# Last batch's tail: reordered overlap of the busiest expert's first two tiles with the final normalisation, gating and weight splitting on ScalarE, TensorE and VectorE

A Trainium2 kernel in raw Bass, reviewed for correctness before it was run.

## The reference

~~~python
import numpy as np
import jax
import jax.numpy as jnp
def _softmax(x, axis=-1):
    return jax.nn.softmax(x, axis=axis)
def _gelu(x):
    return jax.nn.gelu(x, approximate=True)
def _silu(x):
    return jax.nn.silu(x)
def _sigmoid(x):
    return jax.nn.sigmoid(x)
def _layernorm(x, axis=-1, eps=1e-05):
    m = jnp.mean(x, axis=axis, keepdims=True)
    v = jnp.var(x, axis=axis, keepdims=True)
    return (x - m) / jnp.sqrt(v + eps)
def _scatter_add(tgt, idx, src, axis=0):
    return tgt.at[idx].add(src)
def _segment_sum(src, seg, n):
    return jax.ops.segment_sum(src, seg, n)
kernel_name = 'mk_sandwich_d1_jaxref_r4_1c79d3'
def setup_inputs(seed: int=0):
    np.random.seed(seed)
    _w = jnp.asarray
    def _L0_attn_setup():
        import jax, jax.numpy as jnp
        import numpy as np
        DIM = 256
        HEADS = 1
        HDIM = DIM // HEADS
        INNER = 16
        B, L = (2, 1024)
        ROPE_BASE = 32.0
        def _apply_rope(x, pos, base):
            d = x.shape[-1]
            inv_freq = base ** (-jnp.arange(0, d, 2, dtype=jnp.float32) / d)
            ang = pos[:, None].astype(jnp.float32) * inv_freq
            emb = jnp.concatenate([ang, ang], axis=-1)
            cos = jnp.cos(emb)[None, :, None, :].astype(x.dtype)
            sin = jnp.sin(emb)[None, :, None, :].astype(x.dtype)
            x1, x2 = (x[..., :d // 2], x[..., d // 2:])
            rot = jnp.concatenate([-x2, x1], axis=-1)
            return x * cos + rot * sin
        key = jax.random.key(seed)
        ks = jax.random.split(key, 7)
        hidden_states = jax.random.normal(ks[0], (B, L, DIM), dtype=jnp.float32)
        Wq = jax.random.normal(ks[1], (DIM, DIM), dtype=jnp.float32) * 0.02
        Wk = jax.random.normal(ks[2], (DIM, DIM), dtype=jnp.float32) * 0.02
        fc1_w = jax.random.normal(ks[3], (INNER, 1), dtype=jnp.float32) * 0.1
        fc1_b = jax.random.normal(ks[4], (INNER,), dtype=jnp.float32) * 0.1
        fc2_w = jax.random.normal(ks[5], (DIM, INNER), dtype=jnp.float32) * 0.1
        fc2_b = jax.random.normal(ks[6], (DIM,), dtype=jnp.float32) * 0.1
        return {'hidden_states': hidden_states, 'Wq': Wq, 'Wk': Wk, 'fc1_w': fc1_w, 'fc1_b': fc1_b, 'fc2_w': fc2_w, 'fc2_b': fc2_b}
    _L0_attn_in = _L0_attn_setup()
    def _L0_ffn_setup():
        import jax, jax.numpy as jnp
        import numpy as np
        from jax import lax
        D = 256
        E = 8
        F = 1024
        TOP_K = 2
        key = jax.random.key(seed)
        ks = jax.random.split(key, 8)
        s = 0.02
        return {'x': jax.random.normal(ks[0], (4, 512, D), dtype=jnp.float32), 'gate_w': jax.random.normal(ks[1], (D, E), dtype=jnp.float32) * s, 'gate_b': jnp.zeros((E,), dtype=jnp.float32), 'w1': jax.random.normal(ks[2], (E, D, F), dtype=jnp.float32) * s, 'b1': jnp.zeros((E, F), dtype=jnp.float32), 'w2': jax.random.normal(ks[3], (E, F, D), dtype=jnp.float32) * s, 'b2': jnp.zeros((E, D), dtype=jnp.float32)}
    _L0_ffn_in = _L0_ffn_setup()
    _d = {'L0_attn_hidden_states': _L0_attn_in['hidden_states'], 'L0_attn_Wq': _L0_attn_in['Wq'], 'L0_attn_Wk': _L0_attn_in['Wk'], 'L0_attn_fc1_w': _L0_attn_in['fc1_w'], 'L0_attn_fc1_b': _L0_attn_in['fc1_b'], 'L0_attn_fc2_w': _L0_attn_in['fc2_w'], 'L0_attn_fc2_b': _L0_attn_in['fc2_b'], 'L0_ffn_gate_w': _L0_ffn_in['gate_w'], 'L0_ffn_gate_b': _L0_ffn_in['gate_b'], 'L0_ffn_w1': _L0_ffn_in['w1'], 'L0_ffn_b1': _L0_ffn_in['b1'], 'L0_ffn_w2': _L0_ffn_in['w2'], 'L0_ffn_b2': _L0_ffn_in['b2']}
    _x0 = _d['L0_attn_hidden_states']
    _d['L0_attn_hidden_states'] = jax.random.normal(jax.random.fold_in(jax.random.key(seed), 1), (4, 1024, 256), dtype=_x0.dtype)
    del _x0
    return _d
def reference(L0_attn_hidden_states, L0_attn_Wq, L0_attn_Wk, L0_attn_fc1_w, L0_attn_fc1_b, L0_attn_fc2_w, L0_attn_fc2_b, L0_ffn_gate_w, L0_ffn_gate_b, L0_ffn_w1, L0_ffn_b1, L0_ffn_w2, L0_ffn_b2):
    def _L0_attn_ref(hidden_states, Wq, Wk, fc1_w, fc1_b, fc2_w, fc2_b):
        import jax, jax.numpy as jnp
        import numpy as np
        DIM = 256
        HEADS = 1
        HDIM = DIM // HEADS
        INNER = 16
        B, L = (2, 1024)
        ROPE_BASE = 32.0
        def _apply_rope(x, pos, base):
            d = x.shape[-1]
            inv_freq = base ** (-jnp.arange(0, d, 2, dtype=jnp.float32) / d)
            ang = pos[:, None].astype(jnp.float32) * inv_freq
            emb = jnp.concatenate([ang, ang], axis=-1)
            cos = jnp.cos(emb)[None, :, None, :].astype(x.dtype)
            sin = jnp.sin(emb)[None, :, None, :].astype(x.dtype)
            x1, x2 = (x[..., :d // 2], x[..., d // 2:])
            rot = jnp.concatenate([-x2, x1], axis=-1)
            return x * cos + rot * sin
        b, l, _ = hidden_states.shape
        q = (hidden_states @ Wq.T).reshape(b, l, HEADS, HDIM).astype(jnp.bfloat16)
        k = (hidden_states @ Wk.T).reshape(b, l, HEADS, HDIM).astype(jnp.bfloat16)
        pos = jnp.arange(l)
        q = _apply_rope(q, pos, ROPE_BASE)
        k = _apply_rope(k, pos, ROPE_BASE)
        scores = jnp.einsum('bqhd,bkhd->bhqk', q.astype(jnp.float32), k.astype(jnp.float32)) / HDIM ** 0.5
        causal = jnp.tril(jnp.ones((l, l), dtype=bool))
        exp_qk = jnp.where(causal[None, None], jnp.exp(scores), 0.0)
        o = jnp.swapaxes(exp_qk.sum(axis=-1), 1, 2)
        o = jax.nn.relu(o @ fc1_w.T + fc1_b)
        return o @ fc2_w.T + fc2_b
    def _L0_ffn_ref(x, gate_w, gate_b, w1, b1, w2, b2):
        import jax, jax.numpy as jnp
        import numpy as np
        from jax import lax
        D = 256
        E = 8
        F = 1024
        TOP_K = 2
        B, S, _ = x.shape
        flat = x.reshape(-1, D)
        T = flat.shape[0]
        logits = flat @ gate_w + gate_b
        topv, topi = lax.top_k(logits, TOP_K)
        topw = jax.nn.softmax(topv.astype(jnp.float32), axis=-1).astype(x.dtype)
        routing = jnp.zeros_like(logits).at[jnp.arange(T)[:, None], topi].set(topw)
        def body(acc, params):
            W1e, b1e, W2e, b2e, we = params
            h = jax.nn.gelu(flat @ W1e + b1e, approximate=False)
            out = h @ W2e + b2e
            return (acc + out * we[:, None], None)
        init = jnp.zeros_like(flat)
        final, _ = lax.scan(body, init, (w1, b1, w2, b2, routing.T))
        return final.reshape(B, S, D)
    x = L0_attn_hidden_states
    x = x + _layernorm(_L0_attn_ref(_layernorm(x, axis=-1), L0_attn_Wq, L0_attn_Wk, L0_attn_fc1_w, L0_attn_fc1_b, L0_attn_fc2_w, L0_attn_fc2_b), axis=-1)
    x = x + _layernorm(_L0_ffn_ref(_layernorm(x, axis=-1), L0_ffn_gate_w, L0_ffn_gate_b, L0_ffn_w1, L0_ffn_b1, L0_ffn_w2, L0_ffn_b2), axis=-1)
    return x
_drawn_inputs = setup_inputs
def setup_inputs(seed=0):
    import zlib
    import numpy as np
    out = dict(_drawn_inputs(seed))
    spreads = {'L0_ffn_gate_b': (0.0, 0.1), 'L0_ffn_b1': (0.0, 0.1), 'L0_ffn_b2': (0.0, 0.1)}
    factors = {'L0_attn_Wq': 8.0, 'L0_attn_Wk': 8.0}
    for name, (base, spread) in spreads.items():
        noise = np.random.default_rng([zlib.crc32(name.encode()), seed]).standard_normal(out[name].shape)
        drawn = base * np.exp(spread * noise) if base else spread * noise
        out[name] = jnp.asarray(drawn.astype(out[name].dtype))
    for name, factor in factors.items():
        out[name] = (out[name] * factor).astype(out[name].dtype)
    return out
~~~

## The kernel before

This version passed the check below.

Parts that the change does not touch are left out, as marked.

~~~python
from contextlib import ExitStack
import numpy as np
import concourse.bass as bass
from concourse import mybir
F32 = mybir.dt.float32
F32R = mybir.dt.float32r
BF16 = mybir.dt.bfloat16
I32 = mybir.dt.int32
U32 = mybir.dt.uint32
ALU = mybir.AluOpType
ACT = mybir.ActivationFunctionType
AX_X = mybir.AxisListType.X
P = 128
EPS = 1e-5
RSQRT_MAGIC = float(0x5F3759DF)
MASKED = -1e30
B, L, D = 4, 1024, 256
NT = B * L
KC = D // P
TB = L // P
TT = NT // P
INNER = 16
HK = INNER + 1
HID = 64
NE, F = 8, 1024
FC = F // P
TM = 256
TPE = NT // TM
MAXG = 2 * NT // TM + NE
AHEAD = 2
SG = 4
SPLITS = 4
WQ = FC * D // SPLITS
STEPS = TT // SG
DONE_STEPS = (B - 1) * TB // SG
REGION = NT + TM
XW = D + 4
ONE = 1
NP = NE + 2
C_END, C_TILES, C_ROW = 0, NE, NE + NP
ID_AT, NEXT_AT = 11, 14
WORD_MAX = (1 << 17) - 1
TAB = 64 + TPE
C_ALL = C_ROW + TAB
BATCH_SENT = 2 * TB * 16
SP_ENDS = 4
END_SENT = NE * 16
SEND_FIRST = (6, 8, 11)
BURST = 4
RSQRT_LINKS = 8
HALF = 0.5 * (1.0 - 3.05e-4)
LN1_LINKS = RSQRT_LINKS
ROPE_LINKS = 3
HID_LINKS = 3
MID_LINKS = RSQRT_LINKS + 1 + RSQRT_LINKS
SQUARED = TB // 2
ROUTE_LINKS = 11
# ... lines 58 to 88 left out
def build(nc, x_in, wqT, wkT, fc1_w, fc1_b, fc2_wT, fc2_b, low_rows, gate_w, gate_b, w1, b1T, w2, b2,
# ... lines 90 to 92 left out
    sorted_x = nc.dram_tensor("sorted_x", [NE * REGION, XW], F32).ap()
    sum_y = nc.dram_tensor("sum_y", [NT + TM, D], F32).ap()
    with ExitStack() as ctx:
        def sb(name, shape, dt, c=ctx):
            return c.enter_context(nc.sbuf_tensor(name, shape, dt))
        def sem(name, c=ctx):
            return c.enter_context(nc.semaphore(name))
# ... lines 100 to 130 left out
        def load_first(sp, e, par):
            sp.dma_start(w_stage[par][:, 0, :].rearrange("p (k f) -> p k f", k=KC),
                         w1[bass.ds(e, 1), :, :].rearrange("e (k p) f -> p (e k) f", p=P)
                         ).then_inc(weights_in[par][0], 16)
        def load_second(sp, e, par):
            sp.dma_start(w_stage[par][:, 1, :].rearrange("p (c d) -> p c d", c=FC),
                         w2[bass.ds(e, 1), :, :].rearrange("e (c p) d -> p (e c) d", p=P)
                         ).then_inc(weights_in[par][1], 16)
        def send_rows(pool, c, which):
            rows = xrow_last if c == B - 1 else xrows[:, c * TB:(c + 1) * TB, :]
            for i in which:
                at = c % 2 * 2 * TB + i
                pool.indirect_dma_start(
                    out=sorted_x, out_offset=bass.IndirectOffsetOnAxis(ap=slot_i[:, at:at + 1], axis=0),
                    in_=rows[:, i % TB, :], in_offset=None).then_inc(rows_sent, 16)
        def high_piece(act, e, par, i, q):
            act.activation(w_hi[par][:, i, q * WQ:(q + 1) * WQ], w_stage[par][:, i, q * WQ:(q + 1) * WQ],
                           ACT.Copy).then_inc(w_hi_ready[i], 1)
        def low_piece(dve, e, par, i, q):
            piece = slice(q * WQ, (q + 1) * WQ)
            dve.wait_ge(w_hi_ready[i], e * SPLITS + q + 1)
            low = dve.tensor_tensor(w_lo[par][:, i, piece], w_stage[par][:, i, piece],
                                    w_hi[par][:, i, piece].bitcast(F32), ALU.subtract)
# ... lines 154 to 161 left out
        with ExitStack() as actx:
            def sa(name, shape, dt):
                return sb(name, shape, dt, actx)
            def pa(name, shape, dt):
                return actx.enter_context(nc.psum_tensor(name, shape, dt))
# ... lines 167 to 261 left out
        with ExitStack() as ectx:
            def se(name, shape, dt):
                return sb(name, shape, dt, ectx)
            def pe_sum(name, shape, dt):
                return ectx.enter_context(nc.psum_tensor(name, shape, dt))
# ... lines 267 to 369 left out
        CONSTS = 6 + 12
        TAG_LINKS = 2
# ... lines 372 to 384 left out
        def lower_rows(dve, g, turned):
            dve.wait_ge(xeT_hi_ready, g + 1)
            dve.tensor_tensor(xeT_lo[:], turned, xeT_hi[:].bitcast(F32), ALU.subtract).then_inc(xeT_ready, 1)
        def save_tag(dve, g):
            dve.wait_ge(tile_in, 16 * (g + 1))
# ... lines 390 to 491 left out
        def _(act):
# ... lines 493 to 500 left out
            def turn_hi(b):
                act.wait_ge(projected, b * 8)
                for n in range(2 * KC):
                    h, k = n // KC, n % KC
                    act.wait_ge(xn_turned, b * 4 + n + 1)
                    act.activation(xT_hi[:, k, h * 512:(h + 1) * 512], pT[:, n % 2, :],
                                   ACT.Copy).then_inc(xT_hi_ready, 1)
            def take_qk(b, roped_before, split_from=8):
                act.wait_ge(roped, 2 * roped_before)
                for n in range(8):
                    h, i, m = n // 4, (n // 2) % 2, n % 2
                    act.wait_ge(projected, b * 8 + n + 1)
                    act.activation(qk[:, i, m, h * 512:(h + 1) * 512], pP[:, n % 2, :],
                                   ACT.Copy).then_inc(qk_ready, 1)
                    if b > 0 and n in (1, 2):
                        square(b - 1, range(2 * n - 2, 2 * n))
                    if split_from <= n < split_from + 3:
                        piece = n - split_from
                        if piece == 0:
                            act.wait_ge(weights_in[0][0], 16)
                        high_piece(act, 0, 0, 0, piece)
                    if b > 0 and n in (6, 7):
                        norm_high(b - 1, range(4 + 2 * (n - 6), 6 + 2 * (n - 6)))
            def square(c, tiles):
                for t in tiles:
                    act.wait_ge(attn_added, c * TB + t + 1)
                    act.activation(probs[:, t * D:(t + 1) * D], x_all[:, c * TB + t, :], ACT.Square,
                                   bias=minus_mean[:, c * TB + t:c * TB + t + 1],
                                   accum_out=squares[:, t:t + 1]).then_inc(squared, 1)
            def norm_high(c, tiles, last=False):
                act.wait_ge(x3_stats, c + 1)
                for t in tiles:
                    out = xrow_last[:, t, 0:D] if last else xrows[:, c * TB + t, 0:D]
                    act.activation(out, x_all[:, c * TB + t, :], ACT.Identity,
                                   bias=mshift[:, t:t + 1],
                                   scale=mrstd[:, 1, t:t + 1]).then_inc(x3_ready, 1)
            def take_x3T(c):
                for h in range(2):
                    for k in range(KC):
                        act.wait_ge(x3_turned, c * 4 + KC * h + k + 1)
                        act.activation(x3T[:, k, h * 512:(h + 1) * 512], pT[:, k, :],
                                       ACT.Copy).then_inc(x3T_ready, 1)
            def take_logits(c, h):
                act.wait_ge(logits_done, c)
                act.wait_ge(logitsT_done, c * 2 + h + 1)
                act.activation(logitsT[:, h, :], pLogT[:, h, :], ACT.Identity,
                               bias=gateb[:, 0:1]).then_inc(logitsT_ready, 1)
            def sum_exps(b, tiles):
                act.wait_ge(hid_ready, b + ONE)
                if b > 0:
                    act.wait_ge(squared, b * SQUARED)
                for t in tiles:
                    act.wait_ge(scored, b * TB + t + 1)
                    act.wait_ge(summed, b * TB + t)
                    n = (t + 1) * P
                    act.activation(probs[:, 0:n],
                                   pS[:, 2 * (t % 2):2 * (t % 2) + 2, :].rearrange("p b n -> p (b n)")[:, 0:n],
                                   ACT.Exp, scale=1.0 / D ** 0.5,
                                   accum_out=osum[:, t:t + 1]).then_inc(summed, 1)
            def take_hid(c):
                act.wait_ge(hid_turned, c + 1 + ONE)
                act.activation(hidT[:].rearrange("p g n -> p (g n)"), pT[:, 0, :],
                               ACT.Copy).then_inc(hidT_ready, 1)
            def turn_hi_ahead(g):
                act.wait_ge(tile_turned, g + 1)
                act.activation(xeT_hi[:], pXa[g], ACT.Copy).then_inc(xeT_hi_ready, 1)
            def inner_ahead(g, pieces=()):
                if g > 0:
                    act.wait_ge(h_split, 4 * g + ONE)
                for bk in range(4):
                    act.wait_ge(l1_done, 4 * g + bk + 1)
                    for i in range(2):
                        c = 2 * bk + i
                        a = act.activation(h[:, c, :], l1_bank(g, bk)[:, i * TM:(i + 1) * TM], ACT.Gelu,
                                           bias=b1_now[0][:, c:c + 1])
                    a.then_inc(h_ready, 1)
                    if bk < len(pieces):
                        high_piece(act, 0, 0, 1, pieces[bk])
                    if g == 0 and bk == 2:
                        square(B - 1, range(2))
            def high_inner_ahead(g):
                act.wait_ge(l2_done, 2 * g + ONE)
                for bk in range(4):
                    act.wait_ge(h_ready, 4 * g + bk + 1)
                    act.activation(h_hi[:, 2 * bk:2 * bk + 2, :], h[:, 2 * bk:2 * bk + 2, :],
                                   ACT.Copy).then_inc(h_hi_ready, 1)
            def weigh(c):
                act.wait_ge(gdiff_ready, c + 1)
                act.activation(gexp[:], gdiff[:], ACT.Exp).then_inc(gexp_ready, 1)
            norm_x(0)
            turn_hi(0)
            take_qk(0, 0)
            act.wait_ge(consts_in, 16 * CONSTS)
            sum_exps(0, range(TB))
            def batch(j, split_from=8):
                take_hid(j)
                norm_x(j + 1)
                turn_hi(j + 1)
                take_qk(j + 1, j + 1, split_from)
                take_x3T(j)
                take_logits(j, 0)
                sum_exps(j + 1, range(2))
                take_logits(j, 1)
                sum_exps(j + 1, range(2, TB))
                weigh(j)
            for j in range(B - 2):
                batch(j)
            batch(B - 2, 3)
            high_piece(act, 0, 0, 0, SPLITS - 1)
            take_hid(B - 1)
            turn_hi_ahead(0)
            act.activation(warm[:, 0:1], iota_e[:, 0:1], ACT.Gelu)
            act.wait_ge(busiest_known, 1)
            take_b1(act, 0, busiest(act), 0)
            act.wait_ge(b1_taken, 1)
            act.wait_ge(weights_in[0][1], 16)
            inner_ahead(0, range(2))
            turn_hi_ahead(1)
            square(B - 1, range(2, SQUARED))
            high_inner_ahead(0)
            norm_high(B - 1, range(4, TB), last=True)
            take_x3T(B - 1)
            for q in range(2, SPLITS):
                high_piece(act, 0, 0, 1, q)
            take_logits(B - 1, 0)
            take_logits(B - 1, 1)
            act.activation(warm[:, 1:2], iota_e[:, 0:1], ACT.Exp)
            weigh(B - 1)
            inner_ahead(1)
            high_inner_ahead(1)
        @block.tensor
        def _(pe):
            pe.sem_inc(hid_turned, ONE)
            pe.sem_inc(l2_done, ONE)
            def keep_warm(bank, times):
                for _ in range(times):
                    pe.matmul(bank, identb[:], cos_sb[:, 0:512], start=True, stop=True)
            def turn_x(b):
                for n in range(2 * KC):
                    h, k = n // KC, n % KC
                    if n >= 2:
                        pe.wait_ge(xT_ready, b * 4 + n - 1)
                    for u in range(4):
                        t = 4 * h + u
                        if k == 0:
                            pe.wait_ge(xn_ready, b * TB + t + 1)
                        mm = pe.transpose(pT[:, n % 2, u * P:(u + 1) * P], xn[:, t, k * P:(k + 1) * P], ident[:])
                        if b > 0 and n == 0 and u < 3:
                            keep_warm(pP[:, 0, :], 1)
                    mm.then_inc(xn_turned, 1)
                    if b > 0 and n == 1:
                        keep_warm(pP[:, 0, :], 6)
            def project(b, routed):
                pe.wait_ge(ranks_read, routed + ONE)
                for n in range(8):
# ... lines 656 to 661 left out
                    for k in range(KC):
                        for w, x in ((wqk_lo, xT_hi), (wqk_hi, xT_hi), (wqk_hi, xT_lo)):
                            mm = pe.matmul(pP[:, n % 2, :], w[:, k, i, mo], x[:, k, tok],
                                           start=(k == 0 and w is wqk_lo), stop=(k == KC - 1 and x is xT_lo))
                    mm.then_inc(projected, 1)
            def score(b, tiles):
                pe.wait_ge(attn_added, b * TB)
                for t in tiles:
# ... lines 670 to 674 left out
                    for a in range(0, keys, 512):
                        n = min(512, keys - a)
                        bank = pS[:, 2 * (t % 2) + a // 512, :]
                        last = a + n == keys
                        for m in range(KC):
                            mm = pe.matmul(bank[:, 0:n], qkr[:, 0, m, t * P:(t + 1) * P],
                                           qkr[:, 1, m, a:a + n], start=(m == 0), stop=(m == KC - 1 and not last))
                        if last:
                            mm = pe.matmul(bank[:, n - P:n], identb[:], mask[:], start=False, stop=True)
                    mm.then_inc(scored, 1)
            def attention_mlp(c):
                pe.wait_ge(hid_ready, c + 1 + ONE)
                for g in range(TB // 2):
                    mm = pe.transpose(pT[:, 0, g * P:(g + 1) * P],
                                      hid[:, 2 * g:2 * g + 2, :].rearrange("p t h -> p (t h)"), ident[:])
                mm.then_inc(hid_turned, 1)
# ... lines 691 to 693 left out
                for g in range(TB // 2):
# ... lines 695 to 698 left out
                    if g % 2 == 1:
                        mm.then_inc(mlp_done, 1)
            def turn_ahead(g):
                pe.wait_ge(tile_in, 16 * (g + 1))
                for k in range(KC):
                    for i in range(TM // P):
                        mm = pe.transpose(pXa[g][:, k, i * P:(i + 1) * P], xt[:, i, k * P:(k + 1) * P], ident[:])
                mm.then_inc(tile_turned, 1)
            def first_layer_ahead(g, banks):
                pe.wait_ge(w_split[0], 1)
                pe.wait_ge(xeT_ready, g + 1)
                for bk in banks:
                    if g == 0 and bk >= 2:
# ... lines 712 to 732 left out
            def second_layer_ahead(chunks):
                pe.wait_ge(h_ready, 4 + 3)
                for c in chunks:
                    if c % 2 == 0:
                        pe.wait_ge(h_split, 4 + c // 2 + 1 + ONE)
                    for i in range(TM // P):
                        second_chunk(1, c, i)
            def turn_x3(c, h, ahead=False):
                for k in range(KC):
                    if h == 1:
                        pe.wait_ge(x3T_ready, c * 4 + k + 1)
                    for u in range(4):
                        t = 4 * h + u
                        if k == 0:
                            pe.wait_ge(x3_ready if h else x3_low_ready, c * 4 + u + 1)
                        row = xrow_last[:, t, k * P:(k + 1) * P] if ahead else xrows[:, c * TB + t, k * P:(k + 1) * P]
                        mm = pe.transpose(pT[:, k, u * P:(u + 1) * P], row, ident[:])
                    mm.then_inc(x3_turned, 1)
            def gate_half(c, h):
                for k in range(KC):
                    pe.wait_ge(x3T_ready, c * 4 + KC * h + k + 1)
                    mm = pe.matmul(pLogT[:, h, :], gatew[:, k, :], x3T[:, k, h * 512:(h + 1) * 512],
                                   start=(k == 0), stop=(k == KC - 1))
                mm.then_inc(logitsT_done, 1)
            def turn_logits(c):
                for t in range(TB):
                    if t % 4 == 0:
# ... lines 760 to 762 left out
                mm.then_inc(logits_done, 1)
            def rank(c):
                pe.wait_ge(chosen_ready, c + 1)
                ch = chosen[:].rearrange("p t e -> p (t e)")
                pe.matmul(pRank, tri[:], ch, start=True, stop=True)
                pe.matmul(pTot, ones[:], ch, start=True, stop=True).then_inc(ranked, 1)
            pe.wait_ge(ident_in, 16)
            turn_x(0)
# ... lines 771 to 774 left out
            pe.wait_ge(set_up, 4)
            keep_warm(pT[:, 1, :], 16)
            score(0, range(TB // 2))
            score(0, range(TB // 2, TB))
            pe.wait_ge(set_up, 8)
            keep_warm(pT[:, 1, :], 9)
            for j in range(B - 1):
                attention_mlp(j)
                turn_x(j + 1)
                project(j + 1, j)
                turn_x3(j, 0)
                turn_x3(j, 1)
                pe.wait_ge(qk_ready, (j + 2) * 8)
                gate_half(j, 0)
                score(j + 1, range(2))
                gate_half(j, 1)
                score(j + 1, range(2, TB // 2))
                turn_logits(j)
                score(j + 1, range(TB // 2, TB))
                if j < B - 2:
                    keep_warm(pP[:, 0, :], 4)
                rank(j)
                keep_warm(pP[:, 0, :], 5)
            attention_mlp(B - 1)
            turn_ahead(0)
            keep_warm(pP[:, 0, :], 6)
            pe.wait_ge(ranks_read, B - 1 + ONE)
            first_layer_ahead(0, range(4))
            turn_ahead(1)
            keep_warm(pT[:, 1, :], 9)
            pe.wait_ge(attn_added, B * TB)
            first_layer_ahead(1, range(2))
            turn_x3(B - 1, 0, ahead=True)
            first_layer_ahead(1, range(2, 3))
            turn_x3(B - 1, 1, ahead=True)
            gate_half(B - 1, 0)
            gate_half(B - 1, 1)
            turn_logits(B - 1)
            second_layer_rows(0)
            rank(B - 1)
            first_layer_ahead(1, range(3, 4))
            second_layer_rows(1)
            pe.wait_ge(ranks_read, B + ONE)
            keep_warm(pP[:, 1, :], 8)
            pe.wait_ge(words_ready, 1)
            pe.matmul(pWord, gword[:], ident[:], start=True, stop=True).then_inc(words_turned, 1)
            keep_warm(pP[:, 1, :], 2)
            second_layer_ahead(range(6))
            turn_rows(pe, AHEAD)
            second_layer_ahead(range(6, FC))
        @block.vector
        def _(dve):
            dve.sem_inc(hid_ready, ONE)
            dve.sem_inc(ranks_read, ONE)
            dve.sem_inc(h_split, ONE)
            dve.sem_inc(y_added, ONE)
            def measure_x(b, to, tiles=range(TB)):
                for t in tiles[::2]:
                    s = measure_pair(dve, to[:, t // 2, :], x_all[:, b * TB + t:b * TB + t + 2, :])
                if tiles[-1] == TB - 1:
                    s.then_inc(x_measured, 1)
            def scale_x(call, first, last, stats, nwork):
                dve.wait_ge(x_measured, last)
                ch = Chain(dve, ln1_link, call, LN1_LINKS)
                part = slice(first * TB, last * TB)
                mean, squared = measured(stats)
                dve.tensor_scalar(minus_mean[:, part], mean, -1.0, None, ALU.mult)
                rsqrt(ch, rstd[:, part], squared, [nwork[:, i, :] for i in range(3)])
                dve.scalar_tensor_tensor(out=shift[:, part], in0=mean, scalar=-1.0, in1=rstd[:, part],
                                         op0=ALU.mult, op1=ALU.mult).then_inc(xn_stats, last - first)
                ch.end()
            def turn_lo(b, pieces=range(2 * KC)):
                for n in pieces:
                    h, k = n // KC, n % KC
                    dve.wait_ge(xT_hi_ready, b * 4 + n + 1)
                    tok = slice(h * 512, (h + 1) * 512)
                    dve.tensor_tensor(xT_lo[:, k, tok], pT[:, n % 2, :], xT_hi[:, k, tok].bitcast(F32),
                                      ALU.subtract).then_inc(xT_ready, 1)
            def rope(call, b, taken, n0, n1):
# ... lines 854 to 859 left out
                for m, op in ((0, ALU.subtract), (1, ALU.add)):
                    dve.tensor_tensor(rope_a[:, :, n0:n1], qk[:, :, m, n0:n1], co, ALU.mult)
                    ch(dve.tensor_tensor(rope_b[:, :, n0:n1], qk[:, :, 1 - m, n0:n1], si, ALU.mult))
                    last = dve.tensor_tensor(qkr[:, :, m, n0:n1], rope_a[:, :, n0:n1], rope_b[:, :, n0:n1], op)
                    if m == 0:
                        ch(last)
                ch.end()
                last.then_inc(roped, 2 * n // L)
            def hidden(c):
                dve.wait_ge(summed, (c + 1) * TB)
# ... lines 870 to 883 left out
            def stats_attn(c):
# ... lines 885 to 888 left out
                s.then_inc(attn_measured, 1)
            def split_bank(g, bk):
                cs = slice(2 * bk, 2 * bk + 2)
                dve.wait_ge(h_hi_ready, 4 * g + bk + 1)
# ... lines 893 to 914 left out
                dve.wait_ge(y_meant, 2 * g + i + 1)
                dve.tensor_scalar(ys_ahead[g][:, i, :], ys_ahead[g][:, i, :], y_mean[:, i:i + 1],
                                  weights_ahead[g][:, i:i + 1],
                                  ALU.subtract, ALU.mult).then_inc(y_ready, 1)
            def find_busiest():
                dve.tensor_tensor(held[:], carry[:, :, TB], regions[:], ALU.subtract).then_inc(busy_link, 1)
                dve.wait_ge(busy_link, 1)
                dve.max(most[:], held[:]).then_inc(busy_link, 1)
                dve.wait_ge(busy_link, 2)
                dve.max_index(busy_i[:], most[:], held[:]).then_inc(busiest_known, 1)
            def mid(c, between):
                last = c == B - 1
                work = [mwork[:, i, :] for i in range(3)]
                ch = Chain(dve, mid_link, c, MID_LINKS)
                dve.wait_ge(attn_measured, c + 1)
                rsqrt(ch, mrstd[:, 0, :], measured(mstats[:, 0:TB // 2, :])[1], work)
                if not last:
                    between()
                for t in range(TB):
                    xt = x_all[:, c * TB + t, :]
                    dve.scalar_tensor_tensor(out=xt, in0=pA_pair[:, t // 4, t // 2 % 2, t % 2, :],
                                             scalar=mrstd[:, 0, t:t + 1], in1=xt,
                                             op0=ALU.mult, op1=ALU.add).then_inc(attn_added, 1)
                dve.wait_ge(attn_added, (c + 1) * TB)
                for t in range(SQUARED, TB, 2):
                    s = measure_pair(dve, mstats[:, t // 2, :], x_all[:, c * TB + t:c * TB + t + 2, :])
                ch(s)
                if last:
                    between()
                dve.tensor_scalar(work[0][:, SQUARED:TB], measured(mstats[:, SQUARED // 2:TB // 2, :])[1], 1.0 / D, EPS,
                                  ALU.mult, ALU.add)
                dve.wait_ge(squared, (c + 1) * SQUARED)
                ch(dve.tensor_scalar(work[0][:, 0:SQUARED], squares[:, 0:SQUARED], 1.0 / D, EPS, ALU.mult, ALU.add))
                rsqrt(ch, mrstd[:, 1, :], None, work)
                dve.tensor_tensor(mshift[:], minus_mean[:, c * TB:(c + 1) * TB], mrstd[:, 1, :],
                                  ALU.mult).then_inc(x3_stats, 1)
                ch.end()
                dve.wait_ge(x3_stats, c + 1)
                for t in range(TB // 2):
                    out = xrow_last[:, t, 0:D] if last else xrows[:, c * TB + t, 0:D]
                    dve.tensor_scalar(out, x_all[:, c * TB + t, :], mrstd[:, 1, t:t + 1], mshift[:, t:t + 1],
                                      ALU.mult, ALU.add).then_inc(x3_low_ready, 1)
            routing = [Chain(dve, route_link, c, ROUTE_LINKS) for c in range(B)]
            def choose(c):
                ch = routing[c]
                dve.wait_ge(logits_done, c + 1)
                for t in range(TB):
                    s = dve.max(top8[:, t, :], pLog[:, t * NE:(t + 1) * NE])
                ch(s)
                for t in range(TB):
                    s = dve.max_index(idx8[:, t, :], top8[:, t, :], pLog[:, t * NE:(t + 1) * NE])
                ch(s)
                dve.wait_ge(gexp_ready, c + ONE)
                dve.tensor_tensor(gdiff[:], top8[:, :, 1], top8[:, :, 0], ALU.subtract).then_inc(gdiff_ready, 1)
                ch(dve.tensor_copy(idxf[:], idx8[:, :, 0:2].rearrange("p t k -> p k t")))
                io = iota_e[:].rearrange("p (o e) -> p o e", o=1).to_broadcast([P, TB, NE])
# ... lines 971 to 1010 left out
            def plan_order():
# ... lines 1012 to 1038 left out
                ch(dve.tensor_copy(row_from[:, NP - 1:NP], row0[:, NP - 1:NP]))
            def steer_table(between):
                n = [0]
                def ch(ins):
# ... lines 1043 to 1130 left out
            scale_x(1, 1, 3, stats_mid[:, 0:TB, :], nwork_mid)
            def split_ahead(pieces):
                for piece in pieces:
                    if piece % SPLITS == 0:
                        dve.wait_ge(weights_in[0][piece // SPLITS], 16)
                    low_piece(dve, 0, 0, piece // SPLITS, piece % SPLITS)
            def batch(j):
                hidden(j)
# ... lines 1139 to 1143 left out
                    find_busiest()
                stats_attn(j)
                turn_lo(j + 1, range(0, 2))
                mid(j, lambda: turn_lo(j + 1, range(2, 4)))
                rope(2 * j + 2, j + 1, (j + 1) * 8 + 4, 0, L // 2)
                rope(2 * j + 3, j + 1, (j + 2) * 8, L // 2, L)
                if j == B - 3:
                    scale_x(2, B - 1, B, stats[:, 0:TB // 2, :], nwork)
                if j == B - 2:
                    dve.wait_ge(rows_left, 2 + 1)
                    split_ahead(range(3))
                choose(j)
            for j in range(B - 1):
                batch(j)
            hidden(B - 1)
            place_rows(B - 2)
            dve.wait_ge(busiest_known, 1)
            dve.wait_ge(b2_in, 16)
            e0 = busiest(dve)
            split_ahead(range(3, SPLITS))
            stats_attn(B - 1)
            save_tag(dve, 0)
            lower_rows(dve, 0, pXa[0])
            def turn_ahead():
                lower_rows(dve, 1, pXa[1])
                weigh_rows_ahead(0, e0)
                save_tag(dve, 1)
            mid(B - 1, turn_ahead)
            for bk in range(4):
                split_bank(0, bk)
            dve.wait_ge(rows_left, 2 + 2)
            split_ahead(range(SPLITS, 2 * SPLITS))
            order_experts()
            plan_order()
            choose(B - 1)
            place_rows(B - 1)
            def split_second():
                dve.wait_ge(l2_done, 2 + ONE)
                for bk in range(4):
                    split_bank(1, bk)
            steer_table(split_second)
            for i in range(TM // P):
                take_rows_ahead(0, i, e0)
            weigh_rows_ahead(1, e0)
            lower_rows(dve, AHEAD, pX[:])
            for i in range(TM // P):
                take_rows_ahead(1, i, e0)
            save_tag(dve, AHEAD)
        y_sum = [w_stage[s // 4][:].rearrange("p i f -> p (i f)")[:, s % 4 * SG * D:(s % 4 + 1) * SG * D]
                 .rearrange("p (t d) -> p t d", d=D) for s in range(STEPS)]
        sum_in = [sem(f"sum_in{s}") for s in range(STEPS)]
        y_tiles = sum_y[0:NT, :].rearrange("(p t) d -> p t d", p=P)
        def load_sums(sp, s):
            sp.dma_start(y_sum[s], y_tiles[:, s * SG:(s + 1) * SG, :]).then_inc(sum_in[s], 16)
        def is_last(e):
            return type(e) is int and e == NE - 1
        def over_tiles(eng, start, first, none, tile, roomy=False, between=None, halving=False, last=None):
            def rest(e, who, par, n, base):
                if roomy:
                    fours = (n + 31) & 28
                    with eng.If(n >= 5):
                        with eng.Fori(0, TPE // 4 - 1) as u:
                            with eng.If(fours > 4 * u):
# ... lines 1207 to 1232 left out
            def expert(pair, par, part=0):
# ... lines 1234 to 1238 left out
                if start:
                    start(e, pair, par, base)
                if between and type(part) is int and part == 1:
                    with eng.If(n >= 1):
                        tile(e, who, par, base)
                    between(base)
                    with eng.If(n >= 2):
                        with eng.Fori(0, 3) as v:
# ... lines 1247 to 1282 left out
        def _(sp):
# ... lines 1284 to 1315 left out
            total = ((word >> 5) & 63) + (word & 31)
            def between(base):
                hold(sp, y_left, base + ONE, passed)
                for i in range(2):
# ... lines 1320 to 1334 left out
        def _(pool):
# ... lines 1336 to 1341 left out
            def first(e, who, then, pair, par, g):
                tile(e, who, par, g)
            def last(who, n, v, base, g):
                rows, to = ys_ahead[v & 1], dests_ahead[v & 1]
                for i in range(TM // P):
# ... lines 1347 to 1350 left out
        def _(act):
# ... lines 1352 to 1372 left out
            def first(e, who, then, pair, par, g):
                act.activation(warm[:, bass.ds(e, 1)], iota_e[:, 0:1], ACT.Gelu)
                if not is_last(e):
                    act.wait_ge(weights_in[1 - par][0], (pair + par + 1) * 16)
                    for q in range(2):
                        high_piece(act, e + 1, 1 - par, 0, q)
# ... lines 1379 to 1385 left out
                if not is_last(e):
                    act.wait_ge(l2_done, 2 * g + ONE)
                    act.wait_ge(weights_in[1 - par][1], (pair + par + 1) * 16)
                    for q in range(SPLITS):
                        high_piece(act, e + 1, 1 - par, 1, q)
                    take_b1(act, e + 1, then, 1 - par)
            def none(e, then, pair, par, base):
                if not is_last(e):
                    act.wait_ge(l2_done, 2 * base + ONE)
                    for i in range(2):
                        act.wait_ge(weights_in[1 - par][i], (pair + par + 1) * 16)
                        for q in range(SPLITS):
                            high_piece(act, e + 1, 1 - par, i, q)
# ... lines 1399 to 1403 left out
        def _(pe):
            def start(e, pair, par, base):
                hold(pe, w_split[0], e + 1, passed)
            def tile(e, who, par, g):
                hi, lo = w_hi[par], w_lo[par]
                pe.wait_ge(xeT_ready, g + 1)
                for bk in range(4):
                    for i in range(2):
# ... lines 1412 to 1438 left out
        def _(dve):
            def split_bank(g, bk):
                cs = slice(2 * bk, 2 * bk + 2)
                dve.wait_ge(h_hi_ready, 4 * g + bk + 1)
# ... lines 1443 to 1477 left out
            def first(e, who, then, pair, par, g):
                dve.wait_ge(l2_done, 2 * g + ONE)
                if not is_last(e):
                    dve.wait_ge(weights_in[1 - par][0], (pair + par + 1) * 16)
                    for q in range(2):
                        low_piece(dve, e + 1, 1 - par, 0, q)
# ... lines 1484 to 1490 left out
                for i in range(TM // P):
                    if not is_last(e):
                        if i == 0:
                            dve.wait_ge(weights_in[1 - par][1], (pair + par + 1) * 16)
                        low_piece(dve, e + 1, 1 - par, 1, i)
                    take_rows(who, g, i)
# ... lines 1497 to 1499 left out
            def none(e, then, pair, par, base):
                if not is_last(e):
                    for i in range(2):
                        dve.wait_ge(weights_in[1 - par][i], (pair + par + 1) * 16)
                        for q in range(SPLITS):
                            low_piece(dve, e + 1, 1 - par, i, q)
            def last(who, n, v, base, g):
                y, dest, weight = ys_ahead[v & 1], dests_ahead[v & 1], weights_ahead[v & 1]
                dve.wait_ge(l2_done, 2 * g + ONE)
# ... lines 1509 to 1520 left out
        with ExitStack() as octx:
# ... lines 1522 to 1527 left out
            OUT_LINKS = RSQRT_LINKS
            out_tiles = out_rows.rearrange("(t p) d -> p t d", p=P)
            GROUPS = ((0, 3), (3, 6), (6, 8))
# ... lines 1531 to 1542 left out
            def _(dve):
# ... lines 1544 to 1550 left out
                def apply(v):
                    for s in range(*GROUPS[v]):
                        for u in range(SG):
# ... lines 1554 to 1557 left out
                            if u == SG - 1 or (s == STEPS - 1 and u == SG // 2 - 1):
                                last.then_inc(out_ready, 1)
                for v in range(len(GROUPS)):
                    root(v)
# ... lines 1562 to 1583 left out
def kernel(**inputs):
# ... lines 1585 to 1606 left out
    args = [nc.dram_tensor(k, v.shape, mybir.dt.from_np(v.dtype), kind="ExternalInput").ap() for k, v in arrays.items()]
    args.append(nc.dram_tensor("out", [B, L, D], F32, kind="ExternalOutput").ap())
# ... lines 1609 to 1612 left out
~~~

## The change

The tail of the last batch mixes the end of attention and routing with early work on two tiles of the busiest expert. The change shortens the path to the last batch's gate. ScalarE splits all second-layer weights early and takes the squares ahead of the first two Gelus. TensorE turns the normalised rows and starts the gate before touching tile 1, and VectorE moves tile 1's low part and tile 0's hidden split behind `plan_order()`. Two new TensorE waits, on `x3T_ready` and `xeT_ready`, guard the PSUM banks whose order of use has changed.

~~~diff
--- before.py
+++ after.py
@@ -563,22 +563,20 @@
                                ACT.Copy).then_inc(hidT_ready, 1)
             def turn_hi_ahead(g):
                 act.wait_ge(tile_turned, g + 1)
                 act.activation(xeT_hi[:], pXa[g], ACT.Copy).then_inc(xeT_hi_ready, 1)
-            def inner_ahead(g, pieces=()):
+            def inner_ahead(g):
                 if g > 0:
                     act.wait_ge(h_split, 4 * g + ONE)
                 for bk in range(4):
+                    if g == 0 and bk < 2:
+                        square(B - 1, range(2 * bk, 2 * bk + 2))
                     act.wait_ge(l1_done, 4 * g + bk + 1)
                     for i in range(2):
                         c = 2 * bk + i
                         a = act.activation(h[:, c, :], l1_bank(g, bk)[:, i * TM:(i + 1) * TM], ACT.Gelu,
                                            bias=b1_now[0][:, c:c + 1])
                     a.then_inc(h_ready, 1)
-                    if bk < len(pieces):
-                        high_piece(act, 0, 0, 1, pieces[bk])
-                    if g == 0 and bk == 2:
-                        square(B - 1, range(2))
             def high_inner_ahead(g):
                 act.wait_ge(l2_done, 2 * g + ONE)
                 for bk in range(4):
                     act.wait_ge(h_ready, 4 * g + bk + 1)
@@ -607,22 +605,21 @@
                 batch(j)
             batch(B - 2, 3)
             high_piece(act, 0, 0, 0, SPLITS - 1)
             take_hid(B - 1)
+            act.wait_ge(weights_in[0][1], 16)
+            for q in range(SPLITS):
+                high_piece(act, 0, 0, 1, q)
             turn_hi_ahead(0)
             act.activation(warm[:, 0:1], iota_e[:, 0:1], ACT.Gelu)
             act.wait_ge(busiest_known, 1)
             take_b1(act, 0, busiest(act), 0)
             act.wait_ge(b1_taken, 1)
-            act.wait_ge(weights_in[0][1], 16)
-            inner_ahead(0, range(2))
-            turn_hi_ahead(1)
-            square(B - 1, range(2, SQUARED))
-            high_inner_ahead(0)
+            inner_ahead(0)
             norm_high(B - 1, range(4, TB), last=True)
             take_x3T(B - 1)
-            for q in range(2, SPLITS):
-                high_piece(act, 0, 0, 1, q)
+            high_inner_ahead(0)
+            turn_hi_ahead(1)
             take_logits(B - 1, 0)
             take_logits(B - 1, 1)
             act.activation(warm[:, 1:2], iota_e[:, 0:1], ACT.Exp)
             weigh(B - 1)
@@ -799,21 +796,22 @@
             turn_ahead(0)
             keep_warm(pP[:, 0, :], 6)
             pe.wait_ge(ranks_read, B - 1 + ONE)
             first_layer_ahead(0, range(4))
+            keep_warm(pT[:, 1, :], 10)
+            turn_x3(B - 1, 0, ahead=True)
+            turn_x3(B - 1, 1, ahead=True)
+            gate_half(B - 1, 0)
+            pe.wait_ge(x3T_ready, B * 4)
             turn_ahead(1)
-            keep_warm(pT[:, 1, :], 9)
+            gate_half(B - 1, 1)
+            pe.wait_ge(xeT_ready, 2)
+            turn_logits(B - 1)
             pe.wait_ge(attn_added, B * TB)
             first_layer_ahead(1, range(2))
-            turn_x3(B - 1, 0, ahead=True)
-            first_layer_ahead(1, range(2, 3))
-            turn_x3(B - 1, 1, ahead=True)
-            gate_half(B - 1, 0)
-            gate_half(B - 1, 1)
-            turn_logits(B - 1)
+            rank(B - 1)
+            first_layer_ahead(1, range(2, 4))
             second_layer_rows(0)
-            rank(B - 1)
-            first_layer_ahead(1, range(3, 4))
             second_layer_rows(1)
             pe.wait_ge(ranks_read, B + ONE)
             keep_warm(pP[:, 1, :], 8)
             pe.wait_ge(words_ready, 1)
@@ -938,10 +936,8 @@
                 dve.wait_ge(attn_added, (c + 1) * TB)
                 for t in range(SQUARED, TB, 2):
                     s = measure_pair(dve, mstats[:, t // 2, :], x_all[:, c * TB + t:c * TB + t + 2, :])
                 ch(s)
-                if last:
-                    between()
                 dve.tensor_scalar(work[0][:, SQUARED:TB], measured(mstats[:, SQUARED // 2:TB // 2, :])[1], 1.0 / D, EPS,
                                   ALU.mult, ALU.add)
                 dve.wait_ge(squared, (c + 1) * SQUARED)
                 ch(dve.tensor_scalar(work[0][:, 0:SQUARED], squares[:, 0:SQUARED], 1.0 / D, EPS, ALU.mult, ALU.add))
@@ -1167,16 +1163,17 @@
             def turn_ahead():
                 lower_rows(dve, 1, pXa[1])
                 weigh_rows_ahead(0, e0)
                 save_tag(dve, 1)
-            mid(B - 1, turn_ahead)
-            for bk in range(4):
-                split_bank(0, bk)
+            mid(B - 1, None)
             dve.wait_ge(rows_left, 2 + 2)
             split_ahead(range(SPLITS, 2 * SPLITS))
             order_experts()
             plan_order()
+            turn_ahead()
             choose(B - 1)
+            for bk in range(4):
+                split_bank(0, bk)
             place_rows(B - 1)
             def split_second():
                 dve.wait_ge(l2_done, 2 + ONE)
                 for bk in range(4):
~~~

## The check

The check is the build for the chip, then a run in the instruction-level simulator with its race detector on. The run must end, and the outputs must be finite and agree with the reference within bounds. The ways it can end:

A. it passes
B. a data race: two accesses to the same memory (SBUF, PSUM or DRAM) that nothing orders, a PSUM bank conflict among them
C. a semaphore race: a wait that different increments can meet, or an increment or clear that is not ordered with a wait and can change what the wait sees
D. deadlock or hang: instructions wait on each other for ever, whether the build finds the cycle, the simulator stops, or the run times out
E. NaN or inf turns up in an output or on the way
F. wrong values: finite, but they differ from the reference by more than the check allows
G. a read of memory that was never written or still holds another tile's data, or an access out of bounds
H. the build refuses the kernel: no space, an operand or instruction that the hardware rules do not allow, or a check of the builder such as low-precision accumulation
I. the chip stops the program with an error

## The review, before the run

The arithmetic is unchanged, so the risk lies in ordering, PSUM reuse and cycles of waits.

**Cycles, highest risk.**
- ScalarE now runs `square(B - 1, 0..1)` before Gelu 0. It needs `attn_added` 26, which comes from VectorE's `mid(3)`.
- `mid(3)` follows `lower_rows(dve, 0, pXa[0])`, which needs `xeT_hi_ready` 1. `turn_hi_ahead(0)` still precedes the squares, so this closes.
- `mid(3)` waits for `squared` 16. Batches 0–2 give 12, and bk 0 and bk 1 give two each. Neither batch of squares depends on `x3_stats`.
- TensorE's turns need `x3_low_ready` 13–16 and `x3_ready` 13–16. `norm_high` supplies the latter before `take_x3T`.
- `pe.wait_ge(x3T_ready, B * 4)` is 16, and four batches of four copies reach it without needing tile 1.
- `turn_ahead(1)` gives `tile_turned` 2, then `turn_hi_ahead(1)` gives `xeT_hi_ready` 2, then `lower_rows(1)` gives `xeT_ready` 2. Only then do `turn_logits(3)` and `choose(3)` run. VectorE runs `turn_ahead()` before `choose(B - 1)`, so there is no loop.
- `rank(3)` needs `chosen_ready` 4. `choose(3)` needs `gexp_ready` 4, which `weigh(2)` brings, and ScalarE does that before `inner_ahead(1)` blocks on `h_split` 5. `split_bank(0)` follows `choose(3)`, and `second_layer_rows(0)` follows `rank(3)`.

**PSUM.**
- pT: `turn_x3(3, 0)` now writes both banks without waiting for all Gelus of tile 0. The old code wrote `keep_warm(pT[:, 1, :], 9)` after the same first layer with only `turn_ahead(1)` between, so no live `l1_bank(0, …)` lies in that bank. The old `turn_ahead(1)` was equally unguarded and apparently used the other.
- `pXa[0]` has been read by then, because `first_layer_ahead(0)` waits for `xeT_ready` 1.
- `turn_ahead(1)` comes after `x3T_ready` 16, so ScalarE has read every turned half. `xeT_ready` 2 precedes `turn_logits`, so both readers of `pXa[1]` are done.
- pLogT appears to share pP with tile 0's first layer. `gate_half(3, 0)` waits for `x3T_ready` 13 and 14, which ScalarE raises only after all four Gelus.
- Tile 1's first-layer banks 0–2 used to be live across `turn_x3(3, 1)`, `gate_half` and `turn_logits`, so they are disjoint from those. Bank 3 was already written between rank and `ranks_read`.
- `second_layer_rows(0)` now follows rank. Its result must survive the later `keep_warm(pP[:, 1, :], 8)`, so it is not in the apparent rank bank.

**SBUF reuse.**
- `xeT_hi` and `xeT_lo`: tile 1 overwrites them after ScalarE saw `l1_done` 4, so the first-layer reads of tile 0 are finished.
- `h`: `inner_ahead(1)` waits for `h_split` 5, after all four splits of tile 0.
- `probs`: the squares still follow the last exps through `attn_added`, which follows VectorE's wait for `summed` 32.
- `xt` holds tile 1 longer. `save_tag(1)` still precedes `place_rows(3)` and `steer_table`, so the later refill and row sends keep their order.
- The middle chain: `between` contained no `ch` call of that chain, so the link count stays. Batches 0–2 already run without `between` at that place.

**Weights.**
- All four `high_piece(act, 0, 0, 1, q)` calls follow `weights_in[0][1]` 16, and `w_hi_ready[1]` still reaches 4. `split_ahead(4..8)` waits per piece.
- The new place has `hid_turned` behind it, hence VectorE through `hidden(3)` and its earlier `rows_left` 3.

**Least trust.** The earlier writes to `w_hi[0][:, 1]` deserve the least trust. The allocations are not shown, and attention and expert buffers probably share addresses. If that half overlapped `hidT` or `probs`, the move would race or corrupt weights. The first half is already written while batch 3's attention runs, which speaks against it. The sync engine's order for `load_second` is also hidden. A hang there would need it to depend on `turn_hi_ahead(0)` or later ScalarE work, and nothing shown suggests that.

Shapes, dtypes and numerics are untouched. `inner_ahead` has no caller left that passes pieces, and `mid(B - 1, None)` never calls its argument.

A 0.80, B 0.08, C 0.02, D 0.05, E 0.005, F 0.03, G 0.01, H 0.003, I 0.002.
Forecast: A.

## The result

The version passed the check. It also gave the right result on a Trainium2 chip.

## An earlier try

An earlier version of this change failed with a data race:

~~~text
PsumBankConflict: PSUM bank conflict (core 0): PE WRITE(pT) and the earlier DVE READ(pT) both use PSUM bank 0, partitions 0-31, and nothing orders them: the earlier instruction is DVE instruction #433 and engine PE is only synchronized with DVE instructions through #407. Two engines may not access one 2048-byte PSUM bank within the same 32-partition quadrant at the same time, reads included and whether or not their bytes overlap (here partitions 0-127 on DVE and 0-127 on PE): the bank is one single-ported RAM per partition and the hardware does not arbitrate. On trn2 the NEFF runs to completion and NRT reports TRAINIUM_NC_ERROR_TYPE_PSUM_COLLISION (NRT_EXEC_COMPLETED_WITH_ERR, code 1004), a colliding read can return corrupted data and a colliding Activation or DVE write is mostly dropped; measured for every pairing of a PE write, an Activation read or write and a DVE read or write in one block, clean across quadrants and across banks. Order the two with a semaphore wait, or put them on different banks. (neuron-cc's scheduler fences such pairs, in a pass concourse does not run; Tile serializes the accesses to each PSUM bank.)
[cut]
~~~

From that version to this one:

~~~diff
--- before.py
+++ after.py
@@ -611,20 +611,20 @@
                 high_piece(act, 0, 0, 1, q)
             turn_hi_ahead(0)
             act.activation(warm[:, 0:1], iota_e[:, 0:1], ACT.Gelu)
             act.wait_ge(busiest_known, 1)
             take_b1(act, 0, busiest(act), 0)
             act.wait_ge(b1_taken, 1)
             inner_ahead(0)
             norm_high(B - 1, range(4, TB), last=True)
             take_x3T(B - 1)
+            high_inner_ahead(0)
             turn_hi_ahead(1)
-            high_inner_ahead(0)
             take_logits(B - 1, 0)
             take_logits(B - 1, 1)
             act.activation(warm[:, 1:2], iota_e[:, 0:1], ACT.Exp)
             weigh(B - 1)
             inner_ahead(1)
             high_inner_ahead(1)
         @block.tensor
         def _(pe):
             pe.sem_inc(hid_turned, ONE)
@@ -791,24 +791,26 @@
                 if j < B - 2:
                     keep_warm(pP[:, 0, :], 4)
                 rank(j)
                 keep_warm(pP[:, 0, :], 5)
             attention_mlp(B - 1)
             turn_ahead(0)
             keep_warm(pP[:, 0, :], 6)
             pe.wait_ge(ranks_read, B - 1 + ONE)
             first_layer_ahead(0, range(4))
-            turn_ahead(1)
-            keep_warm(pT[:, 1, :], 9)
+            keep_warm(pT[:, 1, :], 10)
             turn_x3(B - 1, 0, ahead=True)
             turn_x3(B - 1, 1, ahead=True)
             gate_half(B - 1, 0)
+            pe.wait_ge(x3T_ready, B * 4)
+            turn_ahead(1)
             gate_half(B - 1, 1)
+            pe.wait_ge(xeT_ready, 2)
             turn_logits(B - 1)
             pe.wait_ge(attn_added, B * TB)
             first_layer_ahead(1, range(2))
             rank(B - 1)
             first_layer_ahead(1, range(2, 4))
             second_layer_rows(0)
             second_layer_rows(1)
             pe.wait_ge(ranks_read, B + ONE)
             keep_warm(pP[:, 1, :], 8)
~~~

## Which parts matter

Each of these was run through the same check:

- the change without its part at lines 567 to 567 (from `def inner_ahead(g, pieces=()):`) of the kernel before: passed the check
- the change without its part at lines 611 to 611 (from `turn_hi_ahead(0)`) of the kernel before: deadlocked ("DeadlockException: Deadlock detected! / simulate(): machine quiescent with 18 timeline(s) still parked — deadlock: /   core 0 I-132: parked on SemWait { wait: SyncWait { sync_type: semaphore, id: 164, ant_name: Some("ends_ready"), wait_mode: sem_ge_imm, wait_value: Some(1), wait_reg: None }, receive_overhead_ns: 0 }")

## Why

**PSUM bank 0, `pT`.** This is where the earlier try failed, and the repair shows the cause. The report names a TensorE write and an earlier VectorE read of `pT`, with TensorE synchronised only up to VectorE instruction #407 and the read at #433.

In that try `turn_x3` had already made TensorE wait on `x3_low_ready`, which the end of `mid(B - 1, None)` raises. The unsynchronised read therefore comes later in VectorE's order. Of the shown VectorE reads there, `lower_rows(dve, 1, pXa[1])` fits. The reads of `pLog` in `choose(B - 1)` fit less well. The writes that follow them in the shown order are the same in the version that passed.

The try's TensorE order was `turn_ahead(1)`, `keep_warm`, both `turn_x3` calls, both `gate_half` calls, then `turn_logits`. Nothing in the shown lines made the last of these wait for VectorE's low part of tile 1. The kernel before was safe because `first_layer_ahead(1, range(2))`, with its `pe.wait_ge(xeT_ready, g + 1)`, stood before `turn_x3`. Moving that call later also removed this ordering.

The final version restores it in two places:

- `pe.wait_ge(x3T_ready, B * 4)` stands before `turn_ahead(1)`. `take_x3T` raises the semaphore four times per batch, so 16 means ScalarE has copied out every turned half.
- `pe.wait_ge(xeT_ready, 2)` stands before `turn_logits(B - 1)`. `lower_rows` for tile 1 raises it, and that call waits for `xeT_hi_ready` 2, so both readers of `pXa[1]` are finished.

If `pXa[1]` is the first bank of `pT`, the try would also have let `turn_x3` overwrite tile 1 before `turn_hi_ahead(1)` read it. That would give finite wrong values. This is an inference; neither repair was run alone.

**Weight split.** `split_ahead(range(SPLITS, 2 * SPLITS))` waits for `w_hi_ready[1]` 1 to 4. In the shown lines the four new `high_piece(act, 0, 0, 1, q)` calls before `turn_hi_ahead(0)` are the only ones left to supply them ahead of `weigh(B - 1)`, since the change removes the old ones; the others stand in the later expert loop.

The run without that part deadlocked. By the code, VectorE stops in `split_ahead`, after `mid(B - 1, None)` and before `turn_ahead()` and `choose(B - 1)`. TensorE then stops at `xeT_ready` 2 and ScalarE in `weigh(B - 1)`, which needs `gdiff_ready` 4. The next increments of `w_hi_ready[1]` in the shown code stand in the expert loop, behind the point where ScalarE has stopped. The printed wait on `ends_ready` is probably downstream.

**Squares.** `mid(3)` waits for `squared` 16. The first three batches give 12. `range(2 * bk, 2 * bk + 2)` for `bk` 0 and 1 gives four more. They wait for `attn_added`, which VectorE raises after `lower_rows(dve, 0, pXa[0])`, and `turn_hi_ahead(0)` stands before the squares on ScalarE.

**Hidden tile `h`.** `split_bank(0, bk)` now follows `choose(B - 1)`, and `inner_ahead(1)` waits for `h_split` 5. It holds because what those splits need of ScalarE, `take_logits` and `high_inner_ahead(0)` among it, precedes `inner_ahead(1)`. The shown wait on `gexp_ready` in `choose(B - 1)` covers the batch before, so `choose(B - 1)` does not wait for `weigh(B - 1)`.

**Tile 1 over tile 0.** `turn_hi_ahead(1)` rewrites `xeT_hi` after `inner_ahead(0)` saw `l1_done` 4, so tile 0's first layer has been read.

The run without the signature part passed, since `inner_ahead(0)` then takes the default. The evidence does not settle the PSUM layout, nor which of the two TensorE waits suffices alone. The swap of `high_inner_ahead(0)` and `turn_hi_ahead(1)` closes no cycle in the shown lines either way; it was not run apart.

## On a chip

The result states that this version was also right on a Trainium2 chip. In general, the PSUM page of the Trainium skill says the chip neither arbitrates nor stalls a collision, and that a read near the edge of the overlap can be wrong without an error. The semaphore order in the code is therefore the firmer ground, and one right chip run does not measure other timings.

## The review in hindsight

The review was right, and the deciding step was the PSUM paragraph: "`xeT_ready` 2 precedes `turn_logits`, so both readers of `pXa[1]` are done", together with `x3T_ready` 16 before `turn_ahead(1)`. The earlier try, whose repair moved `turn_ahead(1)` and added both waits, failed on exactly that kind of access. The count "`w_hi_ready[1]` still reaches 4" was also load-bearing, as the deadlocked run shows.

The ranking did not point at the place where the earlier try failed, though the doubt about hidden allocations was fair. The review gave least trust to early writes of `w_hi[0][:, 1]` and possible shared SBUF addresses. The earlier try failed elsewhere, in the reuse of `pT`. The moved `first_layer_ahead(1, range(2))` had carried the old ordering, and the review never says that the new waits replace it. It closed the place correctly without naming it as the most fragile.

## What to carry to other kernels

When a call is moved later on one engine, list the waits inside it and ask which later writes relied on them. Where such a wait guarded another buffer's reuse, check that some other wait still orders every engine that reads the bank, and put one back where none does: here ScalarE's copy and VectorE's subtract both read the turned tile. When work that raises a semaphore is moved, count the increments that still come ahead of each wait; the run without the moved weight split deadlocked on such a gap.
